# A change to a kernel

A Trainium2 kernel in raw Bass. Each change is traced through the code before it is run; then its result is given, and at the end why.

## The inputs

The reference program's inputs, by name, type and shape:

~~~text
x: float32 [32, 256, 28, 28]
L0_conv_alpha_a1: float32 [1]
L0_conv_beta_a1: float32 [1]
L0_conv_w1: float32 [256, 256, 3, 3]
L0_conv_g1: float32 [256]
L0_conv_b1: float32 [256]
L0_conv_pos1: float32 [256]
L0_conv_neg1: float32 [256]
L0_conv_alpha_a2: float32 [1]
L0_conv_beta_a2: float32 [1]
L0_conv_w2: float32 [256, 256, 3, 3]
L0_conv_g2: float32 [256]
L0_conv_b2: float32 [256]
L0_conv_pos2: float32 [256]
L0_conv_neg2: float32 [256]
~~~

## The kernel

This version passes the check below. Parts that the changes do not touch are left out, as marked.

~~~python
import concourse.bass as bass
from concourse import mybir
from concourse.alu_op_type import AluOpType as ALU
from contextlib import ExitStack
IMAGES, CHANNELS, SIDE = 32, 256, 28
PIX = SIDE * SIDE
HALVES = CHANNELS // 128
PAD = SIDE + 2
TAPS = 9
ROWS = SIDE // 2
TILE = ROWS * SIDE
KINDS = 4
QUAD = 4
QUADS = IMAGES // QUAD
GROUPS = KINDS * HALVES
FAN = CHANNELS * TAPS
IMG = HALVES * PIX
SBOX = (ROWS + 2) * PAD
EPS = 1e-5
PARTS = 3
VALS = 1 + TAPS
WEIGHT_LOADS = 2
LAG = 3
G, B, POS, NEG = 0, 2, 4, 6
PER_LAYER = 8
ALPHA, BETA = 16, 18
PARAMS = 20
C_SEL, C_PLACE, C_ID, C_MASK, C_LO, CONSTS = 0, 1024, 2048, 2176, 2176 + TILE, 2176 + TILE + 2
def binary_resnet_block(nc, x, w1, w2, params, consts, out):
    fp32, bf16, i16 = mybir.dt.float32, mybir.dt.bfloat16, mybir.dt.int16
    ACT = mybir.ActivationFunctionType
    AX = mybir.AxisListType
    ds = bass.ds
    ctx = ExitStack()
    with ctx:
        def sb(name, shape, dt):
            return ctx.enter_context(nc.sbuf_tensor(name, shape, dt))
        def pb(name, shape, dt):
            return ctx.enter_context(nc.psum_tensor(name, shape, dt))
        def sem(name):
            return ctx.enter_context(nc.semaphore(name))
# ... lines 42 to 45 left out
        V = sb("V", [128, 2, HALVES, 2, 2 * ROWS * PAD], bf16)
        M = sb("M", [128, 2, KINDS, HALVES, TILE], i16)
# ... lines 48 to 74 left out
        D = sb("D", [128, HALVES, 128], bf16)
        DT = sb("DT", [128, CHANNELS], bf16)
# ... lines 77 to 81 left out
        def col(n):
            cursor[0] += n
            return small[:, cursor[0] - n:cursor[0]]
        nbeta = col(2)
        alpha = col(2)
# ... lines 87 to 106 left out
        SCR = (IMAGES - 14) * IMG
# ... lines 108 to 148 left out
        placed_dve = sem("placed_dve")
        q_ready = sem("q_ready")
        halves_added = sem("halves_added")
        v_ready = sem("v_ready")
        group_done = sem("group_done")
        pair_copied = sem("pair_copied")
        mid_ready = sem("mid_ready")
        conv_ready = sem("conv_ready")
        half_ready = sem("half_ready")
        chan_done = sem("chan_done")
        chan_all = sem("chan_all")
        chan_copied = sem("chan_copied")
        pool_step = sem("pool_step")
        box_ready = sem("box_ready")
        stat_term = sem("stat_term")
        stat_used = sem("stat_used")
        squared = sem("squared")
        fin_term = sem("fin_term")
        fin_used = sem("fin_used")
        layer_ready = sem("layer_ready")
        straight_ready = sem("straight_ready")
        relu_ready = sem("relu_ready")
        out_ready = sem("out_ready")
        x1_dram = nc.dram_tensor("x1_dram", (IMAGES, CHANNELS, PIX), fp32).ap()
        def dram_image(a, n):
            return a[ds(n, 1), :, :].rearrange("o (h p) n -> p (o h) n", p=128)
        def transformed(j, m, h):
            a = V[:, j % 2, h, 0 if m in (0, 3) else 1, :]
            if m in (0, 3):
                return a.rearrange("p (t two c) -> p t two c", two=2, c=PAD)[:, :, m // 3, :]
            return a.rearrange("p (m t c) -> p m t c", m=2, c=PAD)[:, m - 1, :, :]
        def conv_image(n, o=None):
            if o is None:
                return conv[:, ds(n * IMG, IMG)]
            return conv[:, ds(n * IMG + o * PIX, PIX)]
        PLACE_ORDER = [0, 2, 1, 3]
        PLACED_ACT = [0, 4, 7, 11]
        def first_image(k):
            return k // 2 if k % 2 == 0 else IMAGES - QUAD + k // 2
        FIRST_ENDS = 5
        OPENING_SUMS = {(0, 5): 0, (1, 3): 1, (1, 5): 2, (2, 1): 3, (2, 7): 4, (3, 3): 5}
        def first_bank(c):
            return (prod[:, 0:2, :], prod[:, 2:4, :], term, prod[:, 2:4, :], term)[c]
        def stats_at(g, first, last, j, k, layer=0):
            def place(back):
                return (g - 1, j + QUAD - back) if j < back else (g, j - back)
            found = []
            if last and j == 3:
                slots = {1: (2, 0), 2: (2, 1), 5: (1, 0), 6: (1, 1)}
            elif last and j == 2:
                slots = {1: (3, 0), 2: (3, 1), 5: (2, 0), 6: (2, 1)}
            elif first and j < LAG:
                slots = {}
            elif first and layer == 1:
                slots = {5: (LAG, 0), 7: (LAG, 1)}
            else:
                slots = {2: (LAG, 0), 6: (LAG, 1)}
            if k in slots:
                back, o = slots[k]
                found.append((*place(back), o))
            return found
        def stats_before(g, first, last, j):
            return 2 * (QUAD * g + j - LAG)
        block = ctx.enter_context(nc.Block())
        @block.sync
        def _(sp):
            def load_weights(w, o):
                for c in range(WEIGHT_LOADS):
                    part = slice(c * FAN // WEIGHT_LOADS, (c + 1) * FAN // WEIGHT_LOADS)
                    sp.dma_start(wraw[:, o, part], w[o * 128:(o + 1) * 128, part]).then_inc(w_loaded[o][c], 16)
            for o in range(HALVES):
                load_weights(w1, o)
            sp.dma_start(cst[:, :], consts.bitcast(bf16)).then_inc(const_loaded, 16)
            for j in range(QUAD):
                sp.dma_start(xs[:, j, :, :], dram_image(x, j)).then_inc(x_loaded[j], 16)
# ... lines 224 to 226 left out
            with sp.Fori(1, QUADS) as g:
                for j in range(QUAD):
                    sp.wait_ge(q_ready, 2 * (QUAD * g + j) - 6)
                    sp.dma_start(xs[:, j, :, :], dram_image(x, QUAD * g + j)).then_inc(x_loaded[j], 16)
            sp.wait_ge(conv_ready, IMAGES - 1)
# ... lines 232 to 236 left out
            def store_output(g, k, image):
                sp.wait_ge(out_ready, 2 * (8 * g + k + 1))
                sp.dma_start(dram_image(out, image), ring[k]).then_inc(out_stored[k], 16)
# ... lines 240 to 247 left out
        def _(pe):
            def turn_weights(layer, k):
# ... lines 250 to 254 left out
                if layer == 0:
                    bank = prod[:, k % 4, :]
                    if k >= 4:
                        pe.wait_ge((wturn_act, wturn_dve)[k % 2], (k - 4) // 2 + 1)
                else:
                    bank = spare[:, :]
                    if k:
# ... lines 262 to 267 left out
                            wtr[:, o, m, kw * CHANNELS + h * 128:kw * CHANNELS + h * 128 + 128], ident)
                last.then_inc(wturn_done, 1)
            def turn_rows(nth):
                pe.wait_ge(rows_ready, nth + 1)
                if nth == 1:
                    pe.wait_ge(wturn_act, 8)
                    pe.wait_ge(wturn_dve, 8)
                elif nth:
                    pe.wait_ge(rows_copied, nth)
                if nth == 3:
                    pe.wait_ge(placed_act, PLACED_ACT[nth])
                for o in range(HALVES):
                    last = nc.tensor.transpose(spare[:, :].bitcast(bf16)[:, o * 128:(o + 1) * 128], D[:, o, :], ident)
                last.then_inc(rows_turned, 1)
            def place_rows(nth, k, bank):
                if k == 0:
                    pe.wait_ge(rows_copied, nth + 1)
                for i in range(2):
                    rj = 2 * k + i
                    last = nc.tensor.matmul(bank[:, 256 * i:256 * i + 256],
                                            cst[:, C_PLACE + 128 * rj:C_PLACE + 128 * rj + 128], DT[:, :],
                                            start=True, stop=True)
                last.then_inc(placed, 1)
            def place_beside(nth, k):
                if k == 0:
                    turn_rows(nth)
                elif k <= 4:
                    if k > 1:
                        pe.wait_ge(placed_act, PLACED_ACT[nth] + k - 1)
                    place_rows(nth, k - 1, spare[:, :])
            def place_at_once(nth):
                turn_rows(nth)
                for i, k in enumerate(PLACE_ORDER):
                    place_rows(nth, k, prod[:, i, :])
            def channel_sums(layer, n, j, added):
                if added:
                    pe.wait_ge(halves_added, n - QUAD - 1)
                    images = [both[:, :, :]]
                else:
                    pe.wait_ge(q_ready, 2 * (IMAGES * layer + n) + 2)
                    images = [q[:, j, h, :, :] for h in range(HALVES)]
                sums_to = chan[:, 0:SBOX].rearrange("p (a b) -> p a b", b=PAD)
                for r in range(2):
                    for i, image in enumerate(images):
                        start = j == 0 and r == 0 and i == 0
                        rows, cols = ((0, ROWS + 2), (0, PAD)) if start else ((1 - r, ROWS + 2 - r), (1, PAD - 1))
                        last = nc.tensor.matmul(
                            sums_to[:, rows[0]:rows[1], cols[0]:cols[1]],
                            cst[:, C_SEL + 128 * (4 * r + j):C_SEL + 128 * (4 * r + j) + 128],
                            image[:, ROWS * r + rows[0]:ROWS * r + rows[1], cols[0]:cols[1]],
                            start=start, stop=(j == QUAD - 1 and r == 1 and i == len(images) - 1))
                last.then_inc(chan_done, 1)
            def spread(operand, g, j, o, ready, bank):
                for r in range(2):
                    last = nc.tensor.matmul(bank[:, r, 0:TILE], operand[:, r, j, o * 128:(o + 1) * 128],
                                            box[:, ds(g, 1), :].rearrange("p a b -> p (a b)"), start=True, stop=True)
                last.then_inc(ready, 1)
            def stat_spread(layer, g, j, o, bank=term):
                if bank is not term:
                    pe.wait_ge(pair_copied, GROUPS // 2 * IMAGES * (layer + 1) - 1)
                elif layer == 0:
                    if not (isinstance(g, int) and g == 0 and j == 0 and o == 0):
                        pe.wait_ge(stat_used, 2 * (QUAD * g + j) + o)
                else:
                    pe.wait_ge(stat_used, 2 * (IMAGES + QUAD * g + j) + o)
                if j == 0 and o == 0:
                    pe.wait_ge(box_ready, QUADS * layer + g + 1)
                if isinstance(g, int) and g == 0 and j == 0 and o == 0:
                    pe.wait_ge(placed_act, PLACED_ACT[2 * layer] + 4)
                spread(place_stat, g, j, o, stat_term, bank)
            def products(layer, n, j, k, first):
                o, m = k // KINDS, k % KINDS
                if k == 0:
                    pe.wait_ge(v_ready, IMAGES * layer + n + 1)
                if k % 2 == 0 and (not first or j > 0 or k >= 4 or layer > 0):
                    pe.wait_ge(pair_copied, GROUPS // 2 * (IMAGES * layer + n) + k // 2 - 1)
                i = 0
                for h in range(HALVES):
                    for kw in range(3):
                        last = nc.tensor.matmul(prod[:, k % 4, 0:TILE], wino[layer][:, h, m, kw, o * 128:(o + 1) * 128],
                                                transformed(j, m, h)[:, :, kw:kw + SIDE], start=(i == 0), stop=(i == 5))
                        i += 1
                if k % 2:
                    last.then_inc(group_done, 1)
            def fin_spread(g, j, o, first_ever, stat_before):
                if not first_ever:
                    pe.wait_ge(fin_used, 2 * (QUAD * g + j) + o)
                if stat_before is not None:
                    pe.wait_ge(stat_used, stat_before)
                spread(place_fin, g, j, o, fin_term, term)
            def quad(layer, g, first, last, second=False):
                for j in range(QUAD):
                    n = QUAD * g + j
                    has_fin = layer == 1 and not last
                    opening = layer == 1 and first
                    for k in range(GROUPS):
                        if opening and (j, k) == (0, 2):
                            pe.wait_ge(fin_used, 4)
                        if opening and j == 0:
                            c = FIRST_ENDS + k - 1
                            if k and c < 2 * QUAD:
                                pe.wait_ge(fin_used, c)
                                spread(place_fin, 0, c // 2, c % 2, fin_term, term)
                            elif k in (4, 6):
                                fin_spread(1, 0, (k - 4) // 2, False, None)
                        elif has_fin and k in (0, 4):
                            o = k // 4
                            done = stats_before(g, first, last, j) if o == 0 else stats_before(g, first, last, j) + 1
                            if first:
                                done = 0
                            fin_spread(g + 1, j, o, False, 2 * IMAGES + done)
                        for sg, sj, o in stats_at(g, first, last, j, k, layer):
                            if has_fin:
                                pe.wait_ge(fin_used, 2 * (QUAD * (g + 1) + j) + (1 if k == 2 else 2))
                            elif layer == 1 and last and j == 0 and o == 0:
                                pe.wait_ge(fin_used, 2 * IMAGES)
                            stat_spread(layer, sg, sj, o)
                        if opening:
                            if (j, k) in OPENING_SUMS:
                                summed = OPENING_SUMS[j, k]
                                if summed == QUAD:
                                    pe.wait_ge(chan_copied, QUADS + 1)
                                channel_sums(layer, summed, summed % QUAD, False)
                        elif k == 3 and first and j == 0:
                            channel_sums(layer, 0, 0, False)
                            channel_sums(layer, 1, 1, False)
                        if not opening and k == (5 if layer == 0 and not last and j != 1 else 3) \
                                and not (last and j >= 2):
                            jj = (j + 2) % QUAD
                            gg = g + (j + 2) // QUAD
                            if jj == 0:
                                pe.wait_ge(chan_copied, QUADS * layer + gg)
                            channel_sums(layer, QUAD * gg + jj, jj, layer == 0 and not first)
                        products(layer, n, j, k, first)
                        if first and j == 2:
                            place_beside(2 * layer, k)
                        if second and j == 1:
                            turn_weights(1, k)
            def layer_end(layer):
                for o in range(HALVES):
                    stat_spread(layer, QUADS - 1, QUAD - 1, o, (term, prod[:, 0:2, :])[o])
            for k in range(HALVES * KINDS):
                turn_weights(0, k)
            pe.wait_ge(wturn_act, 4)
            pe.wait_ge(wturn_dve, 4)
            quad(0, 0, True, False)
            quad(0, 1, False, False, second=True)
            with pe.Fori(2, QUADS - 1) as g:
                quad(0, g, False, False)
            quad(0, QUADS - 1, False, True)
            layer_end(0)
            place_at_once(1)
            pe.wait_ge(placed_act, PLACED_ACT[1] + 1)
            pe.wait_ge(placed_dve, 1)
            for c in range(FIRST_ENDS):
                if c == 1:
                    pe.wait_ge(placed_act, PLACED_ACT[1] + 3)
                if c >= 3:
                    pe.wait_ge(fin_used, c - 1)
                spread(place_fin, 0, c // 2, c % 2, fin_term, first_bank(c))
            pe.wait_ge(chan_copied, QUADS)
            quad(1, 0, True, False)
            with pe.Fori(1, QUADS - 1) as g:
                quad(1, g, False, False)
            quad(1, QUADS - 1, False, True)
            layer_end(1)
            pe.wait_ge(pair_copied, IMAGES * GROUPS)
            place_at_once(3)
            pe.wait_ge(placed_act, PLACED_ACT[3] + 3)
            pe.wait_ge(placed_dve, 2)
            def end_image(pos, g, j):
                for o in range(HALVES):
                    if not (isinstance(pos, int) and pos == 0):
                        pe.wait_ge(fin_used, 2 * (IMAGES + pos) + o - 1)
                    spread(place_fin, g, j, o, fin_term, prod[:, 2 * o:2 * o + 2, :])
# ... lines 443 to 448 left out
        def _(act):
            def weight_signs(layer, o):
                act.wait_ge(wmean_ready, 2 * layer + o + 1)
                if layer == 1:
                    act.wait_ge(wtr_ready, o + 1)
                    act.wait_ge(tapsum_ready, o + 1)
                nc.scalar.activation(wsgn[:, o, :, :].rearrange("p k (w i) -> p (k w) i", w=3),
                                     wraw[:, o, :].rearrange("p (i k) -> p k i", k=TAPS),
                                     ACT.Sign, bias=nbeta[:, o:o + 1]).then_inc(wsign_ready, 1)
            def copy_weights(layer, k):
                act.wait_ge(wturn_done, 8 * layer + k + 1)
                bank = prod[:, k % 4, :] if layer == 0 else spare[:, :]
                nc.scalar.activation(wino[layer][:, k // KINDS, k % KINDS, :, :].rearrange("p a b -> p (a b)"),
                                     bank.bitcast(bf16)[:, 0:768], ACT.Copy).then_inc(wturn_act, 1)
            def take_root(nth):
                act.wait_ge(var_ready, nth + 1)
                nc.scalar.activation(root[:, :], t[0][:, :], ACT.Sqrt).then_inc(root_ready, 1)
            def copy_rows(nth):
                act.wait_ge(rows_turned, nth + 1)
                nc.scalar.activation(DT[:, :], spare[:, :].bitcast(bf16)[:, 0:CHANNELS], ACT.Copy).then_inc(rows_copied, 1)
            def copy_place(nth, i, operand, bank, k=None):
                act.wait_ge(placed, 4 * nth + i + 1)
                k = i if k is None else k
                nc.scalar.activation(operand[:, k // 2, 2 * (k % 2):2 * (k % 2) + 2, :].rearrange("p a b -> p (a b)"),
                                     bank, ACT.Copy).then_inc(placed_act, 1)
            def signs(layer, g, j, o, waits_slot):
                n = QUAD * g + j
                if layer == 0:
                    if o == 0:
                        act.wait_ge(x_loaded[j], 16 * (g + 1))
                else:
                    act.wait_ge(layer_ready, 2 * n + o + 1)
                if waits_slot and o == 0:
                    act.wait_ge(chan_done, IMAGES * layer + n - 3)
                    act.wait_ge(v_ready, IMAGES * layer + n - 3)
                nc.scalar.activation(q[:, j, o, 1:SIDE + 1, 1:SIDE + 1],
                                     xs[:, j, o, :].rearrange("p (r c) -> p r c", c=SIDE), ACT.Sign,
                                     bias=sgn_b[layer][:, o:o + 1], scale=sgn_a[layer][:, o:o + 1]).then_inc(q_ready, 1)
            def maxout(g, j, o):
                n = QUAD * g + j
                if isinstance(g, int) and g == 0 and j == 0:
                    act.wait_ge(x_summed, o + 1)
                else:
                    act.wait_ge(x_added[o][j], 16 * g if j == 0 else 16 * (g + 1))
                if not (isinstance(g, int) and g == 0 and j == 0):
                    act.wait_ge(layer_ready, 2 * n + o - 1)
                nc.scalar.activation(straight[:, o, :], xs[:, j, o, :], ACT.Copy,
                                     scale=lin[0][:, o:o + 1]).then_inc(straight_ready, 1)
            def copy_pair(layer, n, j, i, first):
                o, m = i // 2, 2 * (i % 2)
                act.wait_ge(group_done, GROUPS // 2 * (IMAGES * layer + n) + i + 1)
                if i == 0 and (not first or j >= 2 or layer > 0):
                    act.wait_ge(conv_ready, IMAGES * layer + n - 1)
                nc.scalar.activation(M[:, j % 2, m:m + 2, o, :], prod[:, m:m + 2, 0:TILE], ACT.Copy).then_inc(pair_copied, 1)
            def square(layer, g, j, o):
                n = QUAD * g + j
                act.wait_ge(stat_used, 2 * (IMAGES * layer + n) + o + 1)
                if not (layer == 0 and isinstance(g, int) and g == 0 and j == 0 and o == 0):
                    act.wait_ge(squared, 2 * (IMAGES * layer + n) + o)
                nc.scalar.activation(squares[:, :], z[:, o, :], ACT.Square,
                                     accum_out=zsq[:, o, ds(n, 1)]).then_inc(squared, 1)
            def copy_channel_sums(layer, g):
                act.wait_ge(chan_done, IMAGES * layer + QUAD * g + QUAD)
                if layer > 0 or not (isinstance(g, int) and g == 0):
                    act.wait_ge(box_ready, QUADS * layer + g)
                nc.scalar.activation(sums[:, :, :].rearrange("p a b -> p (a b)"), chan[:, 0:SBOX],
                                     ACT.Copy).then_inc(chan_copied, 1)
# ... lines 516 to 529 left out
            def quad(layer, g, first, last, second=False, steps=range(QUAD)):
                for j in steps:
                    n = QUAD * g + j
                    jj = (j + 3) % QUAD
                    gg = g + (j + 3) // QUAD
                    ahead = not (last and j >= 1)
                    placing = first and j == 2
                    def squares_at(*groups):
                        for k in groups:
                            for sg, sj, o in stats_at(g, first, last, j, k, layer):
                                square(layer, sg, sj, o)
                    def turned(k):
                        if second and j == 1:
                            copy_weights(1, k)
                    if layer == 1 and ahead:
                        maxout(gg, jj, 0)
                    if placing:
                        copy_rows(2 * layer)
# ... lines 548 to 552 left out
                    if layer == 1 and ahead:
                        maxout(gg, jj, 1)
                    if placing:
                        copy_place(2 * layer, 1, place_stat, spare[:, :])
# ... lines 557 to 561 left out
                    if ahead:
                        signs(layer, gg, jj, 0, not (first and j == 0) or layer == 1)
                    if placing:
                        copy_place(2 * layer, 3, place_stat, spare[:, :])
                    turned(4)
                    if j == (2 if layer == 1 and first else 1):
                        copy_channel_sums(layer, g)
                    squares_at(5)
                    copy_pair(layer, n, j, 2, first)
                    if layer == 0 and ahead:
                        signs(layer, gg, jj, 1, True)
                    turned(6)
                    squares_at(6)
                    copy_pair(layer, n, j, 3, first)
                    squares_at(7)
                    if layer == 1 and ahead:
                        signs(layer, gg, jj, 1, True)
                    if layer == 0 and first and j == 0:
                        take_root(0)
# ... lines 581 to 584 left out
            def layer_end(layer):
                for o in range(HALVES):
                    square(layer, QUADS - 1, QUAD - 1, o)
# ... lines 588 to 628 left out
            def end_images(g, first):
                for k in range(8):
                    for o in range(HALVES):
# ... lines 632 to 634 left out
                        elif o == 0:
                            act.wait_ge(x1_added[k], 16 * g + (0 if k % 2 else 16))
                        if not first or k >= 2:
                            act.wait_ge(out_ready, count - 3)
                        nc.scalar.activation(straights[:, k % 2, o, :], ring[k][:, o, :], ACT.Copy,
# ... lines 640 to 647 left out
        def _(dve):
            steps = [0]
            def link(ins, meanwhile=None):
                steps[0] += 1
                ins.then_inc(small_step, 1)
                if meanwhile:
                    meanwhile()
                dve.wait_ge(small_step, steps[0])
            ts, tt, stt = nc.vector.tensor_scalar, nc.vector.tensor_tensor, nc.vector.scalar_tensor_tensor
            def weight_means(layer, o):
                if layer == 1:
                    dve.wait_ge(wsign_ready, 2)
                for c in range(FAN // 384):
                    if c % (FAN // 384 // WEIGHT_LOADS) == 0:
                        dve.wait_ge(w_loaded[o][c // (FAN // 384 // WEIGHT_LOADS)], 16 * (layer + 1))
                    last = nc.vector.bn_stats(wst[:, o, c, :], wraw[:, o, c * 384:(c + 1) * 384])
                link(last)
                link(nc.vector.bn_aggr(wmv[:, o, :], wst[:, o, :, :].rearrange("p a b -> p (a b)")))
                ts(nbeta[:, o:o + 1], wmv[:, o, 0:1], -1.0, None, ALU.mult).then_inc(wmean_ready, 1)
            def weight_transform(layer, o):
                dve.wait_ge(wsign_ready, 2 * layer + o + 1)
                if layer == 1:
                    dve.wait_ge(wturn_done, 8)
                g0, g1, g2 = (wsgn[:, o, k, :] for k in range(3))
                ts(wtr[:, o, 0, :], g0, 2.0, None, ALU.mult)
                link(tt(wtr[:, o, 1, :], g0, g2, ALU.add))
                link(tt(wtr[:, o, 2, :], wtr[:, o, 1, :], g1, ALU.subtract))
                tt(wtr[:, o, 1, :], wtr[:, o, 1, :], g1, ALU.add)
                ts(wtr[:, o, 3, :], g2, 2.0, None, ALU.mult).then_inc(wtr_ready, 1)
            def copy_weights(layer, k):
                dve.wait_ge(wturn_done, 8 * layer + k + 1)
                bank = prod[:, k % 4, :] if layer == 0 else spare[:, :]
                nc.vector.tensor_copy(wino[layer][:, k // KINDS, k % KINDS, :, :].rearrange("p a b -> p (a b)"),
                                      bank.bitcast(bf16)[:, 0:768]).then_inc(wturn_dve, 1)
            def tap_sums(o):
                nc.vector.tensor_reduce(tapsum[:, o, :], wsgn[:, o, :, :].rearrange("p k (w i) -> p (k w) i", w=3),
                                        axis=AX.X, op=ALU.add).then_inc(tapsum_ready, 1)
            def ask_root(layer):
                nc.vector.tensor_copy(t[0][:, :], wmv[:, :, 1]).then_inc(var_ready, 1)
            def position_values(layer):
# ... lines 688 to 691 left out
                link(tt(t[1][:, :], t[1][:, :], root[:, :], ALU.add))
                link(ts(alpha[:, :], t[1][:, :], 0.5, None, ALU.mult))
                link(ts(halfk[layer][:, :], alpha[:, :], prm[:, ALPHA + layer:ALPHA + layer + 1], 0.5, ALU.mult, ALU.mult))
                link(nc.vector.reciprocal(t[1][:, :], alpha[:, :]))
                link(tt(t[1][:, :], t[1][:, :], wmv[:, :, 0], ALU.mult))
                link(ts(vals[layer][:, :, 0], t[1][:, :], 2.0, None, ALU.mult))
                link(ts(t[2][:, :], vals[layer][:, :, 0], float(CHANNELS), None, ALU.mult))
                tt(ksquare[layer][:, :], halfk[layer][:, :], halfk[layer][:, :], ALU.mult)
                tt(kgamma[layer][:, :], halfk[layer][:, :], prm[:, PER_LAYER * layer + G:PER_LAYER * layer + G + 2],
                   ALU.mult)
                for o in range(HALVES):
                    link(ts(vals[layer][:, o, 1:VALS], tapsum[:, o, :], 2.0, t[2][:, o:o + 1], ALU.mult, ALU.add))
                link(ts(vals[layer][:, :, 1:VALS], vals[layer][:, :, 1:VALS], prm[:, BETA + layer:BETA + layer + 1], None,
                        ALU.mult))
            def rows(values, nth):
                def lay(part, source):
                    nc.vector.tensor_copy(D[:, :, part], source[:, :, 0])
                    nc.vector.tensor_copy(D[:, :, PARTS + part], source[:, :, 0])
                    return nc.vector.tensor_copy(D[:, :, 32 + TAPS * part:32 + TAPS * (part + 1)], source[:, :, 1:VALS])
                if nth:
                    dve.wait_ge(rows_turned, nth)
# ... lines 713 to 719 left out
            def norm_coefficients(layer):
# ... lines 721 to 723 left out
                link(nc.vector.tensor_reduce(var[:, :], zsq[:, :, :], axis=AX.X, op=ALU.add))
                ts(mean[:, :], t[2][:, :], 1.0 / count, None, ALU.mult)
                link(stt(t[1][:, :], t[2][:, :], 1.0 / count ** 2, t[2][:, :], ALU.mult, ALU.mult))
                link(stt(var[:, :], var[:, :], 1.0 / count, t[1][:, :], ALU.mult, ALU.subtract))
                link(stt(t[1][:, :], var[:, :], 0.0, ksquare[layer][:, :], ALU.max, ALU.mult))
                ts(t[0][:, :], t[1][:, :], EPS, None, ALU.add).then_inc(var_ready, 1)
                middle = 1 + TAPS // 2
                tt(vals[layer][:, :, middle], vals[layer][:, :, middle], mean[:, :], ALU.subtract)
                if layer == 1:
                    tt(kgamma[layer][:, :], kgamma[layer][:, :], turn[0][:, :], ALU.mult)
                    tt(bias[:, :], prm[:, at + B:at + B + 2], turn[0][:, :], ALU.mult)
                else:
                    nc.vector.tensor_copy(bias[:, :], prm[:, at + B:at + B + 2])
                dve.wait_ge(var_ready, 3 + layer)
                link(ts(half[:, :], t[0][:, :], -0.5, None, ALU.mult))
                dve.wait_ge(root_ready, 3 + layer)
                link(nc.vector.reciprocal(t[1][:, :], root[:, :]))
# ... lines 741 to 744 left out
                for o in range(HALVES):
                    last = ts(fvals[:, o, :], vals[layer][:, o, :], scale[:, o:o + 1], None, ALU.mult)
                link(last)
                link(tt(fvals[:, :, middle], fvals[:, :, middle], bias[:, :], ALU.add))
            def sign_coefficients():
                for l in range(2):
                    a = prm[:, ALPHA + l:ALPHA + l + 1]
                    ts(t[0][:, l:l + 1], a, 0.0, None, ALU.is_gt)
                    link(ts(t[1][:, l:l + 1], a, 0.0, None, ALU.is_lt))
                    for o in range(HALVES):
                        link(tt(sgn_a[l][:, o:o + 1], t[0][:, l:l + 1], t[1][:, l:l + 1], ALU.subtract))
                    last = ts(sgn_b[l][:, :], sgn_a[l][:, :], prm[:, BETA + l:BETA + l + 1], -1.0, ALU.mult, ALU.mult)
                last.then_inc(sign_ready, 1)
            def maxout_coefficients():
                dve.wait_ge(sign_ready, 1)
                for l in range(2):
                    p = prm[:, PER_LAYER * l + POS:PER_LAYER * l + POS + 2]
                    n = prm[:, PER_LAYER * l + NEG:PER_LAYER * l + NEG + 2]
                    link(tt(t[1][:, :], p, n, ALU.subtract))
                    link(ts(t[2][:, :], t[1][:, :], -1.0, None, ALU.mult))
                    link(tt(bend[l][:, :], t[1][:, :], t[2][:, :], ALU.max))
                    link(ts(t[3][:, :], t[1][:, :], 0.0, 2.0, ALU.is_ge, ALU.mult))
                    link(ts(turn[l][:, :], t[3][:, :], -1.0, None, ALU.add))
                    if l == 0:
                        link(tt(lin[l][:, :], n, turn[l][:, :], ALU.mult))
                        link(tt(other[:, :], p, turn[l][:, :], ALU.mult))
                    else:
                        link(tt(lin[l][:, :], n, turn[0][:, :], ALU.mult))
                        link(tt(bend[l][:, :], bend[l][:, :], turn[0][:, :], ALU.mult))
                tt(sgn_a[1][:, :], sgn_a[1][:, :], turn[0][:, :], ALU.mult).then_inc(act_ready, 1)
            def transform(layer, n, j, waits_slot):
                dve.wait_ge(q_ready, 2 * (IMAGES * layer + n) + 2)
                if waits_slot:
                    dve.wait_ge(group_done, GROUPS // 2 * (IMAGES * layer + n - 1))
                r = 2 * ROWS
                tt(V[:, j % 2, :, 0, :].rearrange("p h (r c) -> p h r c", c=PAD), q[:, j, :, 0:r, :], q[:, j, :, 2:r + 2, :],
                   ALU.subtract)
                d1, d2 = (q[:, j, :, k:k + r - 1:2, :] for k in (1, 2))
                v12 = V[:, j % 2, :, 1, :].rearrange("p h (m r c) -> p h m r c", m=2, c=PAD)
                tt(v12[:, :, 0, :, :], d1, d2, ALU.add)
                tt(v12[:, :, 1, :, :], d2, d1, ALU.subtract).then_inc(v_ready, 1)
            def add_halves(n, j):
                dve.wait_ge(q_ready, 2 * n + 2)
                dve.wait_ge(chan_done, n)
                inner = slice(1, SIDE + 1)
                tt(both[:, inner, inner], q[:, j, 0, inner, inner], q[:, j, 1, inner, inner],
                   ALU.add).then_inc(halves_added, 1)
            def rows_of(y, m, both_mids, tiles, pairs, dims, mid, ready):
                m = [k.rearrange(tiles, c=SIDE) for k in m]
                both_mids = both_mids.rearrange(tiles, c=SIDE)
                y = y.rearrange(pairs, **dims)
                even, odd = (y[..., k, :] for k in range(2))
                tt(both_mids, m[1], m[2], ALU.add).then_inc(mid_ready, 1)
                tt(odd, m[1], m[2], ALU.subtract).then_inc(mid_ready, 1)
                dve.wait_ge(mid_ready, mid + 1)
                tt(even, m[0], both_mids, ALU.add)
                dve.wait_ge(mid_ready, mid + 2)
                tt(odd, odd, m[3], ALU.subtract).then_inc(ready, 1)
            def combine_half(layer, o):
                done = IMAGES * (layer + 1) - 1
                dve.wait_ge(pair_copied, GROUPS // 2 * done + 2 * (o + 1))
                m = [M[:, (QUAD - 1) % 2, k, o, :] for k in range(KINDS)]
                if o == 0:
                    dve.wait_ge(conv_ready, done)
                count = 2 * done + 2 * layer + 2 * o
                rows_of(conv_image(IMAGES - 1, o), m, msum[:, o, :], "p (t c) -> p t c", "p (t two c) -> p t two c",
                        dict(two=2, c=SIDE), count, (half_ready, conv_ready)[o])
            def combine(layer, n, j):
                done = IMAGES * layer + n
                mid = 2 * done + 2 * layer
                dve.wait_ge(pair_copied, GROUPS // 2 * (done + 1))
                m = [M[:, j % 2, k, :, :] for k in range(KINDS)]
                if not (layer == 0 and isinstance(n, int) and n == 0):
                    dve.wait_ge(conv_ready, done)
                rows_of(conv_image(n), m, msum[:, :, :], "p o (t c) -> p o t c", "p (o t two c) -> p o t two c",
                        dict(o=HALVES, two=2, c=SIDE), mid, conv_ready)
            def statistics(layer, n, o, bank=term):
                count = 2 * (IMAGES * layer + n) + o + 1
                dve.wait_ge(stat_term, count)
                if isinstance(n, int) and n == IMAGES - 1:
                    dve.wait_ge(*((half_ready, layer + 1), (conv_ready, IMAGES * (layer + 1)))[o])
                elif o == 0:
                    dve.wait_ge(conv_ready, IMAGES * layer + n + 1)
                if not (layer == 0 and isinstance(n, int) and n == 0):
                    dve.wait_ge(squared, count - 2)
                two = "p (r c) -> p r c"
                stt(z[:, o, :].rearrange(two, r=2), conv_image(n, o).rearrange(two, r=2), 1.0, bank[:, :, 0:TILE],
                    ALU.mult, ALU.add, accum_out=zsum[:, o, ds(n, 1)]).then_inc(stat_used, 1)
            def normalize(count, n, o, slot, bank):
                dve.wait_ge(fin_term, count + 1)
                two = "p (r c) -> p r c"
                stt(slot[:, o, :].rearrange(two, r=2), conv_image(n, o).rearrange(two, r=2),
                    scale[:, o:o + 1], bank[:, :, 0:TILE], ALU.mult, ALU.add).then_inc(fin_used, 1)
            def normalize1(g, j, o, first):
                if not first and o == 0:
                    dve.wait_ge(x1_stored[j], 16 * g)
                    dve.wait_ge(q_ready, 2 * (IMAGES + QUAD * g + j - QUAD + 1))
                if first and o == 0:
                    dve.wait_ge(q_ready, 2 * (IMAGES - QUAD + j + 1))
                normalize(2 * (QUAD * g + j) + o, QUAD * g + j, o, xs[:, j, :, :], term)
            def bend1(g, j, o):
                dve.wait_ge(straight_ready, 2 * (QUAD * g + j) + o + 1)
                stt(xs[:, j, o, :], xs[:, j, o, :], other[:, o:o + 1], straight[:, o, :], ALU.mult,
                    ALU.max).then_inc(layer_ready, 1)
            def quad(layer, g, first, last, second=False, steps_here=range(QUAD)):
                for j in steps_here:
                    n = QUAD * g + j
                    fin = layer == 1 and not last
                    bent = layer == 1 and not (last and j >= 1)
                    gg, jj = g + (j + 3) // QUAD, (j + 3) % QUAD
                    turning = second and j == 1
                    def statistics_at(*groups):
                        for k in groups:
                            for sg, sj, o in stats_at(g, first, last, j, k, layer):
                                statistics(layer, QUAD * sg + sj, o)
                    if fin:
                        normalize1(g + 1, j, 0, False)
                    if not (last and j == 3):
                        transform(layer, n + 1, (j + 1) % QUAD, not (first and j == 0) or layer == 1)
                    if turning:
                        copy_weights(1, 1)
                    if layer == 0 and not first and not (last and j >= 2):
                        add_halves(n + 2, (j + 2) % QUAD)
                    statistics_at(1, 2)
                    if bent:
                        bend1(gg, jj, 0)
                    if fin:
                        normalize1(g + 1, j, 1, False)
                    if turning:
                        copy_weights(1, 3)
                    if not (first and j == 0):
                        combine(layer, n - 1, (j - 1) % QUAD)
                    if turning:
                        copy_weights(1, 5)
                    statistics_at(5, 6, 7)
                    if turning:
                        copy_weights(1, 7)
                    if bent:
                        bend1(gg, jj, 1)
                    if layer == 0 and first:
                        if j == 0:
                            for o in range(HALVES):
                                tap_sums(o)
                            position_values(0)
                            rows(vals[0], 0)
                        if j == 1:
                            maxout_coefficients()
                        if j >= 1:
                            weight_means(1, j - 1) if j <= 2 else weight_transform(1, 0)
                    if second and j == 0:
                        weight_transform(1, 1)
                    if second and j == 1:
                        ask_root(1)
                    if second and j in (1, 2):
                        tap_sums(j - 1)
                    if second and j == 3:
                        position_values(1)
            def layer_end(layer):
                for o in range(HALVES):
                    combine_half(layer, o)
                    statistics(layer, IMAGES - 1, o, (term, prod[:, 0:2, :])[o])
                dve.wait_ge(stat_used, 2 * IMAGES * (layer + 1))
                dve.wait_ge(squared, 2 * IMAGES * (layer + 1))
            def copy_place(nth):
                dve.wait_ge(placed, 4 * nth + 2)
                k = PLACE_ORDER[1]
                nc.vector.tensor_copy(place_fin[:, k // 2, 2 * (k % 2):2 * (k % 2) + 2, :].rearrange("p a b -> p (a b)"),
                                      prod[:, 1, :]).then_inc(placed_dve, 1)
# ... lines 913 to 933 left out
            def end_first(j, o):
                c = 2 * j + o
                dve.wait_ge(q_ready, 2 * (IMAGES - QUAD + j + 1))
                normalize(c, j, o, xs[:, j, :, :], first_bank(c) if c < FIRST_ENDS else term)
            dve.wait_ge(first_loaded, 16)
            for o in range(HALVES):
# ... lines 940 to 974 left out
            def bend_out(g, k, o):
                dve.wait_ge(relu_ready, 2 * (8 * g + k) + o + 1)
                stt(ring[k][:, o, :], ring[k][:, o, :], turn[1][:, o:o + 1], straights[:, k % 2, o, :], ALU.mult,
                    ALU.add).then_inc(out_ready, 1)
            def end_images(g, first, behind):
                for k in range(8):
                    for o in range(HALVES):
# ... lines 982 to 987 left out
                        elif first:
                            normalize(count, first_image(k), o, ring[k], bank)
                        else:
                            if o == 0:
                                dve.wait_ge(out_stored[k], 16 * g)
                            normalize(count, 8 * g + k - QUAD, o, ring[k], bank)
                    if not first or k >= behind:
                        for o in range(HALVES):
                            bend_out(g if k >= behind else g - 1, (k - behind) % 8, o)
            behind = 3
            dve.wait_ge(chan_done, 2 * IMAGES)
            end_images(0, True, behind)
            with dve.Fori(1, IMAGES // 8) as g:
# ... lines 1001 to 1005 left out
        def _(pool):
# ... lines 1007 to 1029 left out
            def add_input(g, j, o):
                pool.wait_ge(fin_used, 2 * (QUAD * g + j) + o + 1)
                nc.gpsimd.dma_start(xs[:, j, o, :], x[ds(QUAD * g + j, 1), o * 128:(o + 1) * 128, :].rearrange(
                    "o p n -> p (o n)"), accum_op=ALU.add).then_inc(x_added[o][j], 16)
# ... lines 1034 to 1045 left out
            def quad(g, last, first=False):
                for j in range(QUAD):
                    if not last:
                        for o in range(HALVES):
                            add_input(g + 1, j, o)
                    if j == (2 if first else 1):
                        pool.wait_ge(fin_term, 2 * (QUAD * g + QUAD))
                        box_sums(1, g, 0)
# ... lines 1054 to 1057 left out
            for k in range(8):
# ... lines 1059 to 1064 left out
                pool.wait_ge(layer_ready, 2 * image + 2)
                pool.wait_ge(q_ready, 2 * (IMAGES + image) + 2)
                for o in range(HALVES):
                    pool.wait_ge(fin_used, 2 * (IMAGES + k) + o + 1)
# ... lines 1069 to 1074 left out
def shape_constants():
# ... lines 1076 to 1092 left out
    c[:, C_ID:C_ID + 128] = np.eye(128)
    return (c.view(np.uint32) >> 16).astype(np.uint16)
def kernel(**inputs):
    import numpy as np
    import concourse.bacc as bacc
    from concourse.bass_utils import run_bass_kernel_spmd as run
    def half_columns(name):
        return np.ascontiguousarray(inputs[name]).reshape(HALVES, 128).T
    params = np.concatenate(
        [half_columns(f"L0_conv_{k}{l}") for l in (1, 2) for k in ("g", "b", "pos", "neg")]
# ... lines 1103 to 1112 left out
    args = [nc.dram_tensor(k, a.shape, mybir.dt.from_np(a.dtype), kind="ExternalInput").ap() for k, a in arrays.items()]
    args.append(nc.dram_tensor("out", (IMAGES, CHANNELS, PIX), mybir.dt.float32, kind="ExternalOutput").ap())
    binary_resnet_block(nc, *args)
    r = run(nc, [arrays], core_ids=[0])
    return r.results[0]["out"].reshape(IMAGES, CHANNELS, SIDE, SIDE)
~~~

## The check

Each version is built for the chip and then run in the instruction-level simulator with its race detector on. The run must end, and the outputs must be finite and agree with the reference within bounds. A version can fail by a data race, a semaphore race, a deadlock, NaN or inf, wrong values, a read of memory that it has not written, or a refusal by the build. The simulator fills memory that was never written with NaN and refuses most reads of bytes that still belong to an earlier tile. The race detector takes semaphore waits and drains, with what follows from them, as order. Queue order serves between TensorE's matmuls and transposes, except in the row-tile case below; on another engine it does not order a compute instruction's write after an earlier compute instruction's read, whatever the distance. It also counts as data races, when nothing orders them, two engines on one PSUM bank and 32-partition quadrant, reads included; two matmuls from different row tiles of one tiling mode into one bank and quadrant; and two Pool instructions in which different Q7 cores both read or both write the same 16 partitions, the cores being counted from each operand's start partition. A wait on an engine's compute instruction covers its earlier compute instructions. Most reads of SBUF or PSUM bytes last written under another tensor's name are refused, padding included.

## Change 1, to the kernel above

~~~diff
--- before.py
+++ after.py
@@ -185,6 +185,10 @@
         PLACED_ACT = [0, 4, 7, 11]
         def first_image(k):
             return k // 2 if k % 2 == 0 else IMAGES - QUAD + k // 2
+        def halves_count(layer, g, j, first):
+            if first or layer == 1 and j % 2:
+                return None
+            return QUAD * g + j - QUAD - 1 if layer == 0 else IMAGES - QUAD + 2 * g + j // 2 - 2
         FIRST_ENDS = 5
         OPENING_SUMS = {(0, 5): 0, (1, 3): 1, (1, 5): 2, (2, 1): 3, (2, 7): 4, (3, 3): 5}
         def first_bank(c):
@@ -300,8 +304,8 @@
                 for i, k in enumerate(PLACE_ORDER):
                     place_rows(nth, k, prod[:, i, :])
             def channel_sums(layer, n, j, added):
-                if added:
-                    pe.wait_ge(halves_added, n - QUAD - 1)
+                if added is not None:
+                    pe.wait_ge(halves_added, added)
                     images = [both[:, :, :]]
                 else:
                     pe.wait_ge(q_ready, 2 * (IMAGES * layer + n) + 2)
@@ -387,17 +391,17 @@
                                 summed = OPENING_SUMS[j, k]
                                 if summed == QUAD:
                                     pe.wait_ge(chan_copied, QUADS + 1)
-                                channel_sums(layer, summed, summed % QUAD, False)
+                                channel_sums(layer, summed, summed % QUAD, None)
                         elif k == 3 and first and j == 0:
-                            channel_sums(layer, 0, 0, False)
-                            channel_sums(layer, 1, 1, False)
+                            channel_sums(layer, 0, 0, None)
+                            channel_sums(layer, 1, 1, None)
                         if not opening and k == (5 if layer == 0 and not last and j != 1 else 3) \
                                 and not (last and j >= 2):
                             jj = (j + 2) % QUAD
                             gg = g + (j + 2) // QUAD
                             if jj == 0:
                                 pe.wait_ge(chan_copied, QUADS * layer + gg)
-                            channel_sums(layer, QUAD * gg + jj, jj, layer == 0 and not first)
+                            channel_sums(layer, QUAD * gg + jj, jj, halves_count(layer, gg, jj, first))
                         products(layer, n, j, k, first)
                         if first and j == 2:
                             place_beside(2 * layer, k)
@@ -783,9 +787,9 @@
                 v12 = V[:, j % 2, :, 1, :].rearrange("p h (m r c) -> p h m r c", m=2, c=PAD)
                 tt(v12[:, :, 0, :, :], d1, d2, ALU.add)
                 tt(v12[:, :, 1, :, :], d2, d1, ALU.subtract).then_inc(v_ready, 1)
-            def add_halves(n, j):
-                dve.wait_ge(q_ready, 2 * n + 2)
-                dve.wait_ge(chan_done, n)
+            def add_halves(layer, n, j):
+                dve.wait_ge(q_ready, 2 * (IMAGES * layer + n) + 2)
+                dve.wait_ge(chan_done, IMAGES * layer + n)
                 inner = slice(1, SIDE + 1)
                 tt(both[:, inner, inner], q[:, j, 0, inner, inner], q[:, j, 1, inner, inner],
                    ALU.add).then_inc(halves_added, 1)
@@ -863,8 +867,8 @@
                         transform(layer, n + 1, (j + 1) % QUAD, not (first and j == 0) or layer == 1)
                     if turning:
                         copy_weights(1, 1)
-                    if layer == 0 and not first and not (last and j >= 2):
-                        add_halves(n + 2, (j + 2) % QUAD)
+                    if halves_count(layer, g, j, first) is not None and not (last and j >= 2):
+                        add_halves(layer, n + 2, (j + 2) % QUAD)
                     statistics_at(1, 2)
                     if bent:
                         bend1(gg, jj, 0)
~~~

### Trace

1. Hunks in order.
   - Hunk 1 adds `halves_count(layer, g, j, first)`, which gives None or a threshold for semaphore `halves_added`.
   - Hunk 2 makes `channel_sums` (PE) take that threshold as `added`. If it is not None, PE waits for it and reads `both`, otherwise it reads `q`.
   - Hunk 3 passes None in the opening and first-quad calls, and `halves_count(layer, gg, jj, first)` in the general call.
   - Hunk 4 gives `add_halves` (DVE) a layer, which offsets the image number in its `q_ready` and `chan_done` thresholds by `IMAGES * layer`.
   - Hunk 5 makes DVE's `quad` call it whenever `halves_count(layer, g, j, first)` is not None and not `(last and j >= 2)`.
   - No buffer or bank is new.

2. `halves_count` in layer 0. It returns `QUAD * g + j - QUAD - 1`, which is n - 5 for n = 4g + j. The old wait was `n - QUAD - 1` with the same n. In the first quad `first` gives None, as `layer == 0 and not first` gave False. The expression `first or layer == 1 and j % 2` parses as `first or (layer == 1 and j % 2)`, and `j` is a Python integer, so nothing is tested at run time. Only `g` may be a loop variable, and it stands in plain arithmetic. Layer 0 waits are unchanged.

3. How many increments does layer 0 make? The call in DVE's `quad` runs for every j in quads 1 to 7, except j = 2 and 3 of the last. That is 7 * 4 - 2 = 26, for images 6 to 31. PE's first wait is for image 6 at 6 - 5 = 1, and its last for image 31 at 26. Both agree with the producer. `halves_added` therefore stands at 26 when layer 0 ends. The printed `then_inc(halves_added, 1)` is in `add_halves`, and the changed call is its printed caller. Its signature now needs three arguments, so a hidden two-argument call would not run.

4. Which images does DVE add in layer 1? With `first` true the function returns None, so quad 0 makes none. From quad 1 on, j = 0 and j = 2 call `add_halves(1, n + 2, (j + 2) % QUAD)`.
   - Quad 1, j = 0: image 6, bringing the count to 27.
   - Quad 1, j = 2: image 8, bringing it to 28.
   - Quad 2, j = 0: image 10, bringing it to 29.
   - Last quad, j = 0: image 30; j = 2 is excluded.
   
   The parity of the DVE's j equals that of (j + 2) % 4, so both engines choose the same even images.

5. Might layer 1 quad 0 also add, through a call with `first` false? The DVE main calls lie in left-out lines. The printed code of that quad still constrains them: `if not (first and j == 0): combine(layer, n - 1, ...)` would otherwise combine image -1. At j = 2, `stats_at` without `first` uses slots 2 and 6 with `LAG` = 3, and would address image -1. PE's quad(1, 0, True, False) uses the first-quad slots, 5 and 7 from j = 3. So `first` is true at whichever of j = 0 and 2, the two even steps that could add, DVE's `quad` runs there. The count entering quad 1 is 26.

6. What does PE wait for in layer 1? The opening takes images 0 to 5 from `q` by `OPENING_SUMS`, with None. In quad 1, j = 0, k = 3: jj = 2, gg = 1, n = 6. The threshold is `IMAGES - QUAD + 2 * g + j // 2 - 2` = 32 - 4 + 2 + 1 - 2 = 29. The producer's count for image 6 is 27, by step 4. A middle image, n = 16 (g = 4, j = 0), asks 28 + 8 + 0 - 2 = 34, while the adds of images 6, 8, 10, 12, 14 and 16 make 26 + 6 = 32. The last, n = 30 (g = 7, j = 2), asks 28 + 14 + 1 - 2 = 41, against 26 + 13 = 39. The threshold is two too high everywhere: layer 0 made IMAGES - QUAD - 2 adds and the formula takes IMAGES - QUAD.

7. Does the surplus merely delay PE until image 10 has been added? Reaching 29 needs the adds of images 8 and 10. The add of image 8 has `dve.wait_ge(chan_done, IMAGES * layer + n)` = 40. At that moment PE has issued the sums of layer 0 (32) and of images 0 to 5 of layer 1, so `chan_done` is at most 38. Images 6 and 7 come after the blocked wait in PE's program. So 40 is not reached.

8. DVE stops even earlier. PE waits at k = 3, before `products(1, 4, 0, 3, ...)`, so the second pair of image 4 never increments `group_done`. ACT's `copy_pair` for i = 1 waits on that increment. DVE's quad 1, j = 1 runs `combine(1, 4, 0)`, which waits for `pair_copied` at 4 * 37 = 148. That cannot arrive, so DVE does not reach j = 2, where image 8 would be added. No printed increment by another engine raises `halves_added`. The cycle PE, ACT, DVE, PE closes.

9. Could the first layer-1 add itself be held up? It needs `q_ready` >= 78 and `chan_done` >= 38. Sums of images 0 to 5 are issued by quad 0's (3, 3), before the blocked place, so 38 is reachable. Image 6's signs come in ACT's quad 0, j = 3, from `bend1` earlier on DVE's queue. So 27 is reachable and 29 is not.

10. Other places, briefly. `both` is overwritten at image 8 only after `chan_done` 40, which covers the matmuls of image 6 that read it. The zero border of `both` is outside `inner`, and its contents are not altered. For odd images PE waits on `q_ready` and reads `q` for both halves, as before. The slot of `q` is refilled by `signs` after `chan_done` of `IMAGES * layer + n - 3`, which counts the sum of the slot's previous image; DVE's added read of `q` precedes that sum through `halves_added`. Operands are the same SBUF bf16 tiles on the same engines, so no new legality question appears. In the printed lines these close.

11. Weighing. Layer 0 should run as before. In layer 1, at the sum of image 6, PE waits for `halves_added` >= 29 while only 27 can exist until PE proceeds. This holds on every schedule and precedes any output store of layer 1. No earlier fault was found. The forecast is a hang.

Verdict before the run: it deadlocks (chance of passing: 3 in 100).

### Result

The version deadlocked.

~~~text
DeadlockException: Deadlock detected!
simulate(): machine quiescent with 22 timeline(s) still parked — deadlock:
  Core 0: DVE waits for PE, PE waits for DVE.
  The program has branches, so an instruction said to be still to come may never run.
  Core 0: DVE is stuck at I-6697 (FusedRegOps, just before kernel.py:840): fin_term (Sem178) is 17 and mus
~~~

## Trying a fix

Step 6 found it: at image 6, PE asks `halves_added` for 29 against 27, before `fin_spread` at k = 4. `fin_term` therefore stays at the message's 17, while DVE's `normalize1(2, 0, 1, False)` needs 18 (target cut off). Subtracting 4, not 2, restores each threshold.

~~~diff
--- before.py
+++ after.py
@@ -189,5 +189,5 @@
             if first or layer == 1 and j % 2:
                 return None
-            return QUAD * g + j - QUAD - 1 if layer == 0 else IMAGES - QUAD + 2 * g + j // 2 - 2
+            return QUAD * g + j - QUAD - 1 if layer == 0 else IMAGES - QUAD + 2 * g + j // 2 - 4
         FIRST_ENDS = 5
         OPENING_SUMS = {(0, 5): 0, (1, 3): 1, (1, 5): 2, (2, 1): 3, (2, 7): 4, (3, 3): 5}
~~~

Image 6 now asks for 27, image 16 for 32 and image 30 for 39, each the count after its own add. The next overwrite of `both` waits for `chan_done` past the preceding read, so no increment races the wait. DVE's caller only tests for None and is unaffected. The remaining risk is a later fault that the hang hid, such as a left-out use of `both` or its border in layer 1; it looks small. Chance of passing: 88 in 100.

The patched version passed the check.

The pass confirms that with 4 subtracted the run ends and the outputs agree with the reference; the patched version was not run on a chip. It cures the fault: each layer 1 wait now asks for exactly the count that its own image's add brings. It adds no order beyond that, and the change keeps its layer 1 sums from `both`. The forecast's risk from left-out uses of `both` did not show in this check. The printed lines show no other threshold to mend.

## Why change 1 failed

A wait must not ask for more increments than can precede it; that rule follows from the code. The Trainium skill's page on debugging hangs names unsatisfiable semaphore waits as a cause of hangs, so a chip would hang too (not run). Before the change layer 1 never waited for `halves_added`: its sums waited for `q_ready` and read `q`, so the number of adds in layer 0 did not matter there.

The trace in hindsight. Steps 4 and 6 decided it, and their counts hold.

Step 8 is false in where DVE stops: "DVE's quad 1, j = 1 runs `combine(1, 4, 0)`, which waits for `pair_copied` at 4 * 37 = 148". DVE stops in j = 0, at `normalize1(2, 0, 1, False)`. "The cycle PE, ACT, DVE, PE closes" is therefore false as well: the reported cycle is DVE and PE directly. The conclusion that image 8 is not added holds.

Step 5 inferred DVE's left-out calls from printed lines; the stop in quad 1 and the pass with 26 as the count on entry both fit it. Step 9's doubt is settled: DVE passed the first layer 1 add.

To carry over. When a counting semaphore is carried into a second layer, count the increments the first layer really makes, skipped steps included, and check the first new wait against that count plus the increments that the second layer can make before it (here one); then follow the producer's queue to the first wait that the blocked engine can no longer serve.
